# A change to a kernel

A Trainium2 kernel in raw Bass. Each change is traced through the code before it is run; then its result is given, and at the end why.

## The inputs

From the reference program:

~~~python
kernel_name = 'mk_decoder_postln_d2_seqx_r4_f333b7'
~~~

The reference program's inputs, by name, type and shape:

~~~text
x: float32 [4, 512, 512]
ctx_1024: float32 [4, 512, 256]
fside_BxSx2_0: float32 [4, 512, 2]
L0_attn_Wq: float32 [512, 512]
L0_attn_bq: float32 [512]
L0_attn_Wk: float32 [512, 512]
L0_attn_bk: float32 [512]
L0_attn_Wv: float32 [512, 512]
L0_attn_bv: float32 [512]
L0_attn_Wo: float32 [512, 512]
L0_attn_bo: float32 [512]
L0_xattn_Wq: float32 [128, 256]
L0_xattn_bq: float32 [128]
L0_xattn_Wk: float32 [128, 256]
L0_xattn_bk: float32 [128]
L0_ffn_down_w: float32 [512, 256]
L0_ffn_down_b: float32 [256]
L0_ffn_up_w: float32 [256, 512]
L0_ffn_up_b: float32 [512]
L0_ffn_router_w: float32 [512, 8]
L0_ffn_router_b: float32 [8]
L0_ffn_shared_w1: float32 [256, 256]
L0_ffn_shared_b1: float32 [256]
L0_ffn_shared_w2: float32 [256, 256]
L0_ffn_shared_b2: float32 [256]
L0_ffn_core_w: float32 [512, 512]
L0_ffn_core_b: float32 [512]
L0_ffn_e0_w1: float32 [256, 256]
L0_ffn_e0_b1: float32 [256]
L0_ffn_e0_w2: float32 [256, 256]
L0_ffn_e0_b2: float32 [256]
L0_ffn_e1_w1: float32 [256, 512]
L0_ffn_e1_b1: float32 [512]
L0_ffn_e1_w2: float32 [512, 256]
L0_ffn_e1_b2: float32 [256]
L0_ffn_e2_w1: float32 [256, 768]
L0_ffn_e2_b1: float32 [768]
L0_ffn_e2_w2: float32 [768, 256]
L0_ffn_e2_b2: float32 [256]
L0_ffn_e3_w1: float32 [256, 1024]
L0_ffn_e3_b1: float32 [1024]
L0_ffn_e3_w2: float32 [1024, 256]
L0_ffn_e3_b2: float32 [256]
L0_ffn_e4_w1: float32 [256, 256]
L0_ffn_e4_b1: float32 [256]
L0_ffn_e4_w2: float32 [256, 256]
L0_ffn_e4_b2: float32 [256]
L0_ffn_e5_w1: float32 [256, 512]
L0_ffn_e5_b1: float32 [512]
L0_ffn_e5_w2: float32 [512, 256]
L0_ffn_e5_b2: float32 [256]
L0_ffn_e6_w1: float32 [256, 768]
L0_ffn_e6_b1: float32 [768]
L0_ffn_e6_w2: float32 [768, 256]
L0_ffn_e6_b2: float32 [256]
L0_ffn_e7_w1: float32 [256, 1024]
L0_ffn_e7_b1: float32 [1024]
L0_ffn_e7_w2: float32 [1024, 256]
L0_ffn_e7_b2: float32 [256]
L1_attn_Wqkv: float32 [512, 3072]
L1_attn_Wo: float32 [2048, 512]
L1_xattn_Wq: float32 [512, 512]
L1_xattn_Wkv: float32 [256, 1024]
L1_xattn_Wout: float32 [512, 512]
L1_xattn_bout: float32 [512]
L1_ffn_w_gate: float32 [2048, 512]
L1_ffn_w_up: float32 [2048, 512]
L1_ffn_w_down: float32 [512, 2048]
~~~

## The kernel

This version passes the check below. Parts that the changes do not touch are left out, as marked.

~~~python
from contextlib import ExitStack
import concourse.bass as bass
import numpy as np
from concourse import mybir
F32 = mybir.dt.float32
F32R = mybir.dt.float32r
BF16 = mybir.dt.bfloat16
I32 = mybir.dt.int32
ACT = mybir.ActivationFunctionType
ALU = mybir.AluOpType
AX = mybir.AxisListType
P = 128
B, S, D = 4, 512, 512
NT = S // P
KD = D // P
CTX_D = 256
KC = CTX_D // P
LN_EPS = 1e-5
INNER = 2048
KI = INNER // P
# ... lines 21 to 26 stand in the diff
def chunked(w):
    return w.rearrange("(k p) n -> p k n", p=P)
def allocator(nc, ctx, stage):
    def sb(name, shape, dtype=F32):
        return ctx.enter_context(nc.sbuf_tensor(f"{stage}_{name}", shape, dtype))
    def sem(name):
        return ctx.enter_context(nc.semaphore(f"{stage}_{name}"))
# ... lines 34 to 36 left out
class Ring:
    def __init__(self, sem, name, size=2):
        self.full, self.free, self.size = sem(f"{name}_full"), sem(f"{name}_free"), size
def layernorm_tail(dve, st, b, row_bias, m, y_bank, mm_at, s):
    if row_bias is not None:
        dve.wait_ge(s.x_loaded, b * 16 + 16)
        for j in range(NT):
            dve.tensor_tensor(m.x_tok[:, b * NT + j, :], m.x_tok[:, b * NT + j, :], row_bias[:], ALU.add)
        dve.drain()
    for j in range(NT):
        dve.wait_ge(s.mm.full, mm_at(j) + 1)
        dve.tensor_tensor(m.x_tok[:, b * NT + j, :], y_bank(j), m.x_tok[:, b * NT + j, :], ALU.add).then_inc(s.mm.free, 1)
        dve.drain()
        tile_statistics(dve, st, j, m.x_tok[:, b * NT + j, :])
    layernorm(dve, st, b, m, s)
def tile_statistics(dve, st, j, rows):
    dve.bn_stats(st.stats[:, j, :], rows)
    dve.drain()
    dve.bn_aggr(st.mean_var[:, j, :], st.stats[:, j, :])
# ... lines 56 to 66 left out
    st = Names()
    st.stats, st.mean_var = sb("ln_stats", [P, NT, 6]), sb("ln_mean_var", [P, NT, 2])
    st.var_eps, st.rstd = sb("ln_var_eps", [P, NT]), sb("ln_rstd", [P, NT])
    return st
def turn_tile(pe, bank, rows, ident, blocks):
    for c in range(blocks):
        last = pe.transpose(bank[:, c * P:(c + 1) * P], rows[:, c * P:(c + 1) * P], ident)
    return last
def blocks_of(bank, n):
    return bank[:, 0:n * P].rearrange("p (c t) -> p c t", c=n)
def setup(nc, m):
    with ExitStack() as ctx:
        _, sem = allocator(nc, ctx, "setup")
# ... lines 80 to 88 left out
def self_attention_0(nc, m, x, Wq, bq, Wk, bk, Wv, bv, Wo, bo, packed, a):
    HEADS, HD = 8, 64
    SCALE = float(np.sqrt(8.0))
    TILES = HEADS * NT
    SLOTS = 6
    GROUP = P // HD
    GROUPS, GT = HEADS // GROUP, GROUP * NT
# ... lines 96 to 102 left out
    SC, TA, TV, MM = F0 + NT, TILES // 2, TILES // 2, 3 * KD + 2 * GROUPS + NT
    with ExitStack() as ctx:
        sb, sem = allocator(nc, ctx, "a0")
# ... lines 106 to 108 left out
        x_rows, x_cols = sb("x_rows", [P, NT, D]), sb("x_cols", [P, KD, S])
# ... lines 110 to 112 left out
        neg_max, row_sum, inv_sum = sb("neg_max", [P, TILES]), sb("row_sum", [P, TILES]), sb("inv_sum", [P, TILES])
        probs, products = sb("probs", [P, SLOTS, S]), sb("products", [P, S])
        turned = [sb(f"turned_{i}", [P, NT, S]) for i in range(TURNED - 2)] + [x_rows, x_cols]
        feats, feats_t = sb("feats", [P, NT, D]), x_cols
        st = norm_buffers(sb)
        sc, ta, tv, mm = m.banks[0:4], m.banks[4:5], m.banks[5:6], m.banks[6:8]
        s = Names()
        s.sc, s.ta, s.tv, s.mm = (Ring(sem, n, len(b)) for n, b in (("sc", sc), ("ta", ta), ("tv", tv), ("mm", mm)))
        s.x_loaded, s.max_ready = sem("x_loaded"), sem("max_ready")
        s.whole_ready, s.high_ready, s.high_done, s.low_done = (sem(n) for n in ("whole_ready", "high_ready", "high_done", "low_done"))
        s.var_ready, s.rstd_ready = sem("var_ready"), sem("rstd_ready")
# ... lines 124 to 256 left out
        def _(dve):
            with dve.Fori(0, B) as b:
                for g in range(3 * KD):
                    c = g % KD
                    if 1 <= g <= PARTS:
                        dve.wait_ge(s.high_ready, b * PARTS + g)
                        for u in range(2):
                            rows, head = slice(u * HD, (u + 1) * HD), 2 * ((g - 1) % KD) + u
# ... lines 265 to 282 left out
                for i in range(TILES + FEATS_LAG + 1):
# ... lines 284 to 299 left out
                    if at == 0 and 0 <= g < GROUPS:
                        n = 3 * KD + 2 * g + 1
                        sums = slice(g * GT, (g + 1) * GT)
                        dve.wait_ge(s.mm.full, b * MM + n + 1)
                        dve.reciprocal(inv_sum[:, sums], row_sum[:, sums])
                        dve.drain()
                        dve.tensor_tensor(feats[:, :, g * P:(g + 1) * P].rearrange("p j (h d) -> p j h d", h=GROUP),
                                          mm[n % 2].rearrange("p (j h d) -> p j h d", j=NT, h=GROUP),
                                          inv_sum[:, sums].rearrange("p (h j) -> p j h", h=GROUP).unsqueeze(3).to_broadcast([P, NT, GROUP, HD]),
                                          ALU.mult).then_inc(s.mm.free, 1)
                first = 3 * KD + 2 * GROUPS
                dve.wait_ge(w_out, 32)
                dve.wait_ge(x_tok_loaded, 16)
                layernorm_tail(dve, st, b, bo_row, m, lambda j: mm[(first + j) % 2],
                               lambda j: b * MM + first + j, s)
        @block.gpsimd
        def _(pool):
            layernorm_rstd(pool, st, 0, m, s)
# ... lines 318 to 344 stand in the diff
        def _(sp):
# ... lines 346 to 444 stand in the diff
            pool.memset(next_w.w2[:, ALL:, :], 0.0)
            pool.memset(zeros[:], 0.0).then_inc(zeros_made, 1)
            pool.wait_ge(zeros_made, 2)
# ... lines 448 to 454 stand in the diff
HID = [256, 512, 768, 1024, 256, 512, 768, 1024]
EXPERTS, LATENT, TOP_K = len(HID), 256, 2
# ... lines 457 to 467 left out
TILES = SPARE + 1
# ... lines 469 to 475 left out
FIRST = KL * LATENT
# ... lines 477 to 497 left out
    sb, sem = allocator(nc, ctx, "ew")
# ... lines 499 to 507 left out
def load_moe_weights(pool, w, a):
# ... lines 509 to 520 left out
    for e in range(EXPERTS):
        at = slice(CHUNK0[e], CHUNK0[e] + CHUNKS[e])
# ... lines 523 to 530 stand in the diff
    ROUND = 1.5 * 2.0 ** 23
    T = B * NT
    HALVES = NT // 2
    ROWS = KL * TOKENS
    TURN = [SPARE] + list(range(SPARE))
    AHEAD, SLOTS, RETURNED = 4, 3, 8
    LATER = 2
# ... lines 538 to 546 stand in the diff
                      + [("down", b, g) for g in range(KL)] + [("shared", b - 1, h) for h in range(HALVES) if b > 0]]
                     + [("core", 0), ("core", 1)] + [("wide", B - 1, c) for c in range(KL)] + [("core", 2), ("core", 3)]
                     + [("shared", B - 1, h) for h in range(HALVES)] + [("core", t) for t in range(EARLY, T)]
                     + [("base", h, j) for h in range(2) for j in range(NT)] + [("item", i) for i in range(ITEMS)] + [("up", t) for t in range(T)])
    with ExitStack() as ctx:
        sb, sem = allocator(nc, ctx, "moe")
        acc = sb("acc", [P, TILES, ROWS])
        gx = acc[:, 0:T, :].rearrange("p (b k) t -> p b k t", b=B)
        gh_rows = acc[:, T:T + T // 2, :].rearrange("p t (j d) -> p (t j) d", j=SUB)
        turned = w.w2[:].rearrange("p (t j) d -> p t (j d)", j=SUB)
        gb1 = w.w2[:, ALL:ALL + CHOSEN * STRIP // LATENT, :].rearrange("p o d -> p (o d)").rearrange("p (k c) -> p k c", c=STRIP)
        x_cols = sb("x_cols", [P, KD, S])
# ... lines 559 to 570 left out
        ones, below = sb("ones", [P, P]), sb("below", [P, P])
        others_of, adder = sb("others_of", [P, P]), sb("adder", [P, STRIP])
        cost, before = sb("cost", [P, EXPERTS]), sb("before", [P, EXPERTS, EXPERTS])
# ... lines 574 to 584 left out
        first, first_row = sb("first", [P, 2, EXPERTS]), sb("first_row", [P, EXPERTS])
# ... lines 586 to 589 left out
        s.full, s.free = [sem(n) for n in ("hc_full", "lg_full", "mm_full")], [sem(f"free_{i}") for i in range(8)]
# ... lines 591 to 600 left out
        first_raw = item[:, 1:3, 0:EIGHTH]
        ternary = w.down[:].rearrange("p k n -> p (k n)").bitcast(BF16).rearrange("p (i n) -> p i n", i=2)
        abs_sum, abs_total, inv_scale = sb("abs_sum", [P, WEIGHTS, EIGHTHS]), sb("abs_total", [P, WEIGHTS]), sb("inv_scale", [P, WEIGHTS])
        s.sum_in = [sem(f"sum_in_{i}") for i in range(2)]
        s.raw_in, s.ternary_out = [sem(f"raw_in_{i}") for i in range(2)], [sem(f"ternary_out_{i}") for i in range(2)]
        s.abs_summed, s.ternary_ready = sem("abs_summed"), sem("ternary_ready")
        s.x_now_ready, s.returned_used = sem("x_now_ready"), sem("returned_used")
        s.var_ready, s.rstd_ready = sem("var_ready"), sem("rstd_ready")
        block = ctx.enter_context(nc.Block())
        place, fills = {}, {}
        for ring, (first_bank, banks, at) in enumerate(((0, 2, hc_at), (2, 2, lg_at), (4, 4, mm_at))):
            for key, n in at.items():
                place[key], fills[key] = (first_bank + n % banks, n // banks), (s.full[ring], n + 1)
        def bank(key):
            return m.banks[place[key][0]]
        def filled(key):
            return fills[key]
        def room(key):
            i, use = place[key]
            return s.free[i], use + 1
# ... lines 621 to 623 left out
        def full(key):
            return fills[key][0]
        def free(key):
            return s.free[place[key][0]]
        def per_tile(v):
            return v.unsqueeze(2).to_broadcast([P, T, EXPERTS])
        def weight_rows(q):
            i, g = divmod(q, EIGHTHS)
            if i < 2:
                rows = D * INNER // EIGHTHS // D
                return a[("L1_ffn_w_gate", "L1_ffn_w_up")[i]][g * rows:(g + 1) * rows, :].rearrange("(o p) n -> p o n", p=P)
            return a["L1_ffn_w_down"][g // 2 * P:(g // 2 + 1) * P, g % 2 * EIGHTH:(g % 2 + 1) * EIGHTH].rearrange("p (o n) -> p o n", n=D)
        @block.sync
        def _(sp):
# ... lines 638 to 647 stand in the diff
                if i >= SLOTS:
                    sp.wait_ge(*filled(("hidden", i - SLOTS)))
                sp.dma_start(item[:, i % SLOTS, 0:FIRST], source[:, 0:FIRST]).then_inc(s.first_in[i % SLOTS], 16)
                if i >= SLOTS:
                    sp.wait_ge(*filled(("item", i - SLOTS)))
                sp.dma_start(item[:, i % SLOTS, FIRST:], source[:, FIRST:]).then_inc(s.second_in[i % SLOTS], 16)
            def load_rows(n):
                if n >= AHEAD:
                    sp.wait_ge(*emptied(("turn", n - AHEAD)))
                at = TURN[n] * TOKENS
                sp.dma_start(rows_in[:, n % AHEAD, :].rearrange("p (j d) -> p j d", j=SUB),
                             packed.sorted[at:at + TOKENS, :].rearrange("(j p) d -> p j d", p=P)).then_inc(s.rows_in[n % AHEAD], 16)
            def store_tile(t):
# ... lines 661 to 669 stand in the diff
                load_rows(n)
            stored = 0
            for i in range(SLOTS, ITEMS):
                if i + AHEAD < TILES:
                    load_rows(i + AHEAD)
                load_item(i)
                if (stored + 1) * max(PAIRS) + SLOTS <= i:
# ... lines 677 to 681 left out
        def _(pe):
# ... lines 683 to 685 left out
            def turn_x(b):
                for j in range(NT):
                    pe.wait_ge(*room(("x", b, j)))
                    turn_tile(pe, bank(("x", b, j)), m.x_tok[:, b * NT + j, :], m.ident[:], KD).then_inc(full(("x", b, j)), 1)
# ... lines 690 to 759 left out
            pe.wait_ge(*room("rank"))
            pe.matmul(bank("rank")[:, 0:(T + 1) * EXPERTS], ones[:], counts[0][:, PAD - 1:, :].rearrange("p t e -> p (t e)"),
                      start=True, stop=False, skip_group_check=True)
            pe.matmul(bank("rank")[:, 0:T * EXPERTS], below[:], chosen[:].rearrange("p t e -> p (t e)"),
# ... lines 764 to 767 left out
            for t in range(EARLY, T):
                core(t)
            pe.wait_ge(s.gate_ready, 1)
            pe.wait_ge(*room("gates"))
            for t in range(T):
                b, j = divmod(t, NT)
# ... lines 774 to 783 stand in the diff
                g = k % (P // STRIP)
                last = pe.matmul(bank("const")[g * STRIP:(g + 1) * STRIP, 0:LATENT], gb1[:, k, :], w.w2[:, k, :],
# ... lines 786 to 788 left out
            pe.wait_ge(*room("sum"))
            pe.matmul(bank("sum")[:, 0:LATENT], others_of[:], u, start=True, stop=False)
            pe.matmul(bank("sum")[:, 0:LATENT], ones[0:EXPERTS, :], w.b2[:], start=False, stop=True).then_inc(full("sum"), 1)
            pe.wait_ge(*emptied("sum"))
            pe.wait_ge(*emptied("gates"))
            for h in range(2):
                for j in range(NT):
                    pe.wait_ge(*room(("base", h, j)))
                for n in range(2):
                    for j in range(NT):
                        rows = slice(j * STRIP, j * STRIP + EXPERTS)
# ... lines 800 to 821 left out
            def output(i):
                weight = item[:, i % SLOTS, KL * LATENT:2 * KL * LATENT].rearrange("p (c n) -> p c n", c=2)
                pe.wait_ge(s.second_in[i % SLOTS], (i // SLOTS + 1) * 16)
                pe.wait_ge(*emptied(("hidden", i)))
                pe.wait_ge(*room(("item", i)))
# ... lines 827 to 832 left out
            for n in range(AHEAD):
                turn_rows(n)
            hidden(0)
# ... lines 836 to 841 stand in the diff
            for t in range(T):
                pe.wait_ge(s.returned_used, (t + 1) * TOP_K)
                pe.wait_ge(*room(("sums", t)))
                turn_tile(pe, bank(("sums", t)), base[:, t, :], m.ident[:], KL).then_inc(full(("sums", t)), 1)
                pe.wait_ge(*emptied(("sums", t)))
                pe.wait_ge(*room(("up", t)))
# ... lines 848 to 851 left out
        def _(act):
# ... lines 853 to 856 left out
            def copy_rows(b):
                for h in range(HALVES):
                    act.wait_ge(*filled(("rows", b, h)))
# ... lines 860 to 914 left out
        def _(dve):
# ... lines 916 to 933 left out
            def add_magnitudes(first, count):
                for q in range(first, first + count):
                    dve.wait_ge(s.sum_in[q % 2], (q // 2 + 1) * 16)
                    dve.tensor_reduce(abs_sum[:, q // EIGHTHS, q % EIGHTHS:q % EIGHTHS + 1], first_raw[:, q % 2, :], AX.X, ALU.add,
                                      apply_absolute_value=True).then_inc(s.abs_summed, 1)
            def add_core(t):
                x = m.x_tok[:, t, :]
                dve.wait_ge(*filled(("core", t)))
                dve.tensor_tensor(x, bank(("core", t)), x, ALU.add).then_inc(free(("core", t)), 1)
            for b in range(B):
                for j in range(NT):
                    dve.wait_ge(*filled(("x", b, j)))
# ... lines 946 to 963 stand in the diff
            dve.tensor_reduce(top, logit[:], AX.X, ALU.max)
            dve.drain()
            dve.tensor_tensor(logit[:], logit[:], per_tile(top), ALU.subtract).then_inc(s.logit_ready, 1)
            dve.wait_ge(s.exp_ready, 1)
            dve.tensor_reduce(total, prob[:], AX.X, ALU.add)
            dve.drain()
            dve.reciprocal(total, total)
# ... lines 971 to 1072 left out
            dve.reciprocal(g1, den)
# ... lines 1074 to 1076 left out
            dve.drain()
            dve.tensor_tensor(sel2[:], sel2[:], per_tile(g2), ALU.mult)
            dve.drain()
# ... lines 1080 to 1085 stand in the diff
            dve.wait_ge(*filled("sum"))
            dve.tensor_copy(rest, bank("sum")[:, 0:LATENT]).then_inc(free("sum"), 1)
            for h in range(2):
                for j in range(NT):
                    rows = base[:].rearrange("p (h n j) d -> p h n j d", h=2, n=2)[:, h, :, j, :]
                    dve.wait_ge(*filled(("base", h, j)))
                    dve.tensor_tensor(rows, bank(("base", h, j)).rearrange("p (n d) -> p n d", n=2), rows, ALU.add).then_inc(free(("base", h, j)), 1)
            def keep_turned(n):
                dve.wait_ge(*filled(("turn", n)))
                dve.tensor_copy(turned[:, TURN[n], :], bank(("turn", n))).then_inc(free(("turn", n)), 1)
            def weight_scales():
                dve.wait_ge(*filled("scale"))
# ... lines 1098 to 1106 stand in the diff
                dve.wait_ge(s.raw_in[slot], (q // 2 + 1) * 16)
                dve.tensor_scalar(raw[:, slot, :], raw[:, slot, :], inv_scale[:, i:i + 1], ROUND_INT, ALU.mult, ALU.add)
                dve.drain()
                if q >= 2:
                    dve.wait_ge(s.ternary_out[slot], q // 2 * 16)
# ... lines 1112 to 1118 stand in the diff
            for i in range(ITEMS):
                if i + AHEAD < TILES:
                    keep_turned(i + AHEAD)
                tile = dve.value_load(which[i:i + 1, 0:1], min_val=0, max_val=SPARE)
                to = acc[:, bass.ds(tile, 1), :].rearrange("p o n -> p (o n)")
                dve.wait_ge(s.acc_clear, min(i + 2, TILES))
# ... lines 1125 to 1130 stand in the diff
            def combine(t):
                for n, g in enumerate((g1, g2)):
# ... lines 1133 to 1137 left out
            def finish(t):
                b, j = divmod(t, NT)
                x = m.x_tok[:, t, :]
# ... lines 1141 to 1144 left out
                if j == NT - 1:
                    dve.drain()
                    dve.tensor_scalar(norm[b % 2].var_eps[:], norm[b % 2].mean_var[:, :, 1], LN_EPS, None, ALU.add).then_inc(s.var_ready, 1)
            def normalise(b):
                st = norm[b % 2]
                dve.wait_ge(s.rstd_ready, b + 1)
                for j in range(NT):
                    x = m.x_tok[:, b * NT + j, :]
                    dve.tensor_scalar(x, x, st.mean_var[:, j, 0:1], st.rstd[:, j:j + 1], ALU.subtract, ALU.mult)
# ... lines 1154 to 1227 left out
def self_attention_1(nc, m, tables_in, Wqkv, Wo):
    SCALE = HD1 ** -0.5
    TILES, GROUP = HEADS1 * NT, HEADS1 // KV_HEADS1
# ... lines 1231 to 1233 left out
    SLOTS = 5
    Q0, K0, V0 = 0, HEADS1 * HD1, (HEADS1 + KV_HEADS1) * HD1
    OUTS = [(0, HALF_HEADS), (HALF_HEADS, HEADS1 - 4), (HEADS1 - 4, HEADS1 - 2), (HEADS1 - 2, HEADS1)]
    FIRST = [("key", 0), ("key", 1), ("v", 0), ("key", 2), ("v", 1), ("key", 3), ("query", 0)]
# ... lines 1238 to 1241 left out
    plan, mm_at, banks = [], {piece: i for i, piece in enumerate(FIRST)}, len(FIRST)
# ... lines 1243 to 1266 left out
    SC, TA, MM = NT + TILES, TILES, banks
    with ExitStack() as ctx:
        sb, sem = allocator(nc, ctx, "a1")
# ... lines 1270 to 1275 left out
        neg_max, row_sum, inv_sum = sb("neg_max", [P, TILES]), sb("row_sum", [P, TILES]), sb("inv_sum", [P, TILES])
        probs = sb("probs", [P, SLOTS, S])
        x_rows = probs[:, 0:NT, :]
        probs_t = sb("probs_t", [P, 2, NT, S])
# ... lines 1280 to 1282 left out
        st, neg_mean, shift = norm_buffers(sb), sb("neg_mean", [P, NT]), sb("shift", [P, NT])
        s = Names()
        s.x_loaded, s.max_ready, s.inv_ready, s.probs_ready, s.made = (sem(n) for n in ("x_loaded", "max_ready", "inv_ready", "probs_ready", "made"))
        s.var_ready, s.rstd_ready = sem("var_ready"), sem("rstd_ready")
# ... lines 1287 to 1289 left out
        sc, ta, mm = m.banks[0:4], m.banks[4:6], m.banks[6:8]
        s.sc, s.ta, s.mm = (Ring(sem, n, len(b)) for n, b in (("sc", sc), ("ta", ta), ("mm", mm)))
# ... lines 1292 to 1313 left out
        def _(pe):
            for ring in (s.sc, s.ta, s.mm):
                pe.sem_inc(ring.free, ring.size)
            def turn_x(b):
                pe.wait_ge(s.x_loaded, b * 16 + 16)
                for j in range(NT):
                    pe.wait_ge(s.sc.free, b * SC + j + 1)
                    turn_tile(pe, sc[j], x_rows[:, j, :], m.ident[:], KD).then_inc(s.sc.full, 1)
            def batch(b, last_one):
                def project(p):
                    g = bank_of(p)
                    pe.wait_ge(s.mm.free, b * MM + g + 1)
                    if p < KV_HEADS1:
                        pe.wait_ge(s.key_low_ready, b * KV_HEADS1 + p + 1)
                    else:
                        pe.wait_ge(s.query_low_ready, b * HEADS1 + p - KV_HEADS1 + 1)
                    n = 0
                    for k in range(KD):
                        for weight, x in ((w_high, x_high), (w_high, x_low), (w_low, x_high)):
                            last = pe.matmul(mm[g % 2], weight[:, p % 2, k, :], x[:, k, :], start=n == 0, stop=n == 3 * KD - 1)
                            n += 1
                    last.then_inc(s.mm.full, 1)
# ... lines 1336 to 1351 left out
                for step in plan:
                    for kind, n in step:
# ... lines 1354 to 1380 left out
                        elif kind == "out":
                            pe.wait_ge(w_out, 16)
                            o, j = divmod(n, NT)
                            first, end = OUTS[o]
# ... lines 1385 to 1393 left out
        def _(act):
            def split(b, p):
                if p >= 2:
                    act.wait_ge(s.mm.full, b * MM + bank_of(p - 2) + 1)
                first = of_split(p)
# ... lines 1399 to 1406 left out
            def batch(b, last_one):
# ... lines 1408 to 1416 left out
                for step in plan:
# ... lines 1418 to 1425 left out
                    for kind, n in step:
# ... lines 1427 to 1434 left out
                        if kind == "scores" and n > 0 or kind == "turn" and n == TILES - TURN_LAG:
# ... lines 1436 to 1438 left out
                            act.activation(probs[:, i % SLOTS, 0:t1], probs[:, i % SLOTS, 0:t1], ACT.Copy,
                                           scale=inv_sum[:, i:i + 1]).then_inc(s.probs_ready, 1)
# ... lines 1441 to 1564 left out
def cross_attention_1(nc, m, ctx_in, pos_in, Wq, Wkv, Wout, bout):
    HEADS, HD, PARTS = 32, 16, 4
    ROWS = HD * PARTS
    UNITS, UH = 2 * B, HEADS // 2
    UD = UH * HD
    PAIRS = UH // 2
    GROUP, COLS = 4, 32
    GROUPS = UH // GROUP
    STEPS = PAIRS * NT
    GS = STEPS // GROUPS
# ... lines 1575 to 1578 left out
    PADS, PW = 2, PAIRS // 2
# ... lines 1580 to 1718 left out
        sb, sem = allocator(nc, ctx, "x1")
        wq, wkv, wout = sb("wq", [P, KD, D]), sb("wkv", [P, KC, 2 * D]), sb("wout", [P, KD, D])
        bout_row = sb("bout_row", [P, D])
        x_cols, c_rows, c_cols = sb("x_cols", [P, KD, S]), sb("c_rows", [P, 2, CTX_D]), sb("c_cols", [P, KC, S])
# ... lines 1723 to 1732 left out
        neg_max, inv_sum = sb("neg_max", [P, 2, NT, GROUP]), sb("inv_sum", [P, 2, NT, GROUP])
        shift, shift_rows = sb("shift", [P, NT, GROUP, 2], F32R), sb("shift_rows", [2 * GROUP, S], F32R)
        st = norm_buffers(sb)
# ... lines 1736 to 1739 left out
        s.x_biased, s.c_loaded, s.made, s.ident_ready = sem("x_biased"), sem("c_loaded"), sem("made"), sem("ident_ready")
# ... lines 1741 to 1744 left out
        s.var_ready, s.rstd_ready = sem("var_ready"), sem("rstd_ready")
# ... lines 1746 to 2113 left out
def ternary_weights(nc, m, w, row, packed):
# ... lines 2115 to 2117 left out
    TILES = D * INNER // (P * 4 * P)
    BANKS = TILES // PARTS
    with ExitStack() as ctx:
        sb, sem = allocator(nc, ctx, "tw")
# ... lines 2122 to 2124 left out
        full = [sem("even_full"), sem("odd_full")]
        free = [sem("even_free"), sem("odd_free")]
# ... lines 2127 to 2133 left out
        def bank(n):
            return m.banks[n % 8].bitcast(BF16)
# ... lines 2136 to 2166 left out
def ternary_ffn(nc, m, packed, out):
    COLS = INNER // 512
    LAST = B * NT - 1
    with ExitStack() as ctx:
        sb, sem = allocator(nc, ctx, "tf")
# ... lines 2172 to 2174 left out
        w.down, w.scale = sb("down", [P, KI, D], BF16), m.scale
# ... lines 2176 to 2182 left out
        st = norm_buffers(sb)
        s = Names()
        s.tq, s.ga, s.up, s.mm = (Ring(sem, n) for n in ("tq", "ga", "up", "mm"))
        s.steps_ready, s.x_shifted = sem("steps_ready"), sem("x_shifted")
        s.made, s.x_ready, s.h_top, s.h_shifted, s.h_ready = (sem(n) for n in ("made", "x_ready", "h_top", "h_shifted", "h_ready"))
        s.var_ready, s.rstd_ready, s.x_done, s.stored, s.ident_made = (sem(n) for n in ("var_ready", "rstd_ready", "x_done", "stored", "ident_made"))
        tq, ga, up, mm = m.banks[0:2], m.banks[2:4], m.banks[4:6], m.banks[6:8]
# ... lines 2190 to 2200 left out
        def _(sp):
            rows = out.rearrange("b (j p) d -> p (b j) d", p=P)
# ... lines 2203 to 2207 left out
        def _(pe):
            def turn_x(t, slot):
                n, bank = x_bank(t), tq[x_bank(t) % 2]
                pe.wait_ge(s.x_ready, t + 1)
                pe.wait_ge(s.tq.free, n + 1)
                turn_tile(pe, bank.bitcast(BF16), quant_x[:, slot, :], ident_b[:], KD).then_inc(s.tq.full, 1)
# ... lines 2214 to 2251 left out
        def _(act):
            def shift_x(t, slot):
                if t >= 2:
                    act.wait_ge(s.x_ready, t - 1)
                act.activation(shifted_x[:, slot, :], m.x_tok[:, t, :], ACT.Identity, bias=round_col[:],
                               scale=q.inv_x[:, t:t + 1]).then_inc(s.x_shifted, 1)
# ... lines 2258 to 2261 left out
            def step(t, slot):
                other = 1 - slot
                if 1 <= t <= LAST + 1:
                    act.wait_ge(s.h_top, t)
                    act.activation(shifted_h[:], inner[:, other, :], ACT.Identity, bias=round_col[:],
                                   scale=inv_h[:, other:other + 1]).then_inc(s.h_shifted, 1)
                if t <= LAST:
                    for c in range(COLS):
                        act.wait_ge(s.ga.full, t * COLS + c + 1)
                        act.activation(gated[:, slot, c * 512:(c + 1) * 512], ga[c % 2], ACT.Silu,
                                       scale=step_gate[:, t:t + 1]).then_inc(s.ga.free, 1)
# ... lines 2273 to 2288 left out
        def _(dve):
# ... lines 2290 to 2300 left out
            def step(t, slot):
# ... lines 2302 to 2328 left out
                if t >= 2:
                    dve.wait_ge(s.rstd_ready, t - 2 + 1)
                    dve.tensor_scalar(x, x, st.mean_var[:, slot, 0:1], st.rstd[:, at], ALU.subtract, ALU.mult).then_inc(s.x_done, 1)
            dve.tensor_copy(ident_b[:], m.ident[:]).then_inc(s.ident_made, 1)
            dve.tensor_scalar(step_gate[:], q.step_x[:], w.scale[:, 0:1], None, ALU.mult)
            dve.tensor_scalar(step_up[:], q.step_x[:], w.scale[:, 1:2], None, ALU.mult).then_inc(s.steps_ready, 1)
# ... lines 2335 to 2338 left out
        def _(pool):
            def step(t, slot):
                at = slice(slot, slot + 1)
                if t >= 2:
                    pool.wait_ge(s.var_ready, t - 2 + 1)
                    pool.tensor_tensor(st.rstd[:, at], st.var_eps[:, at], m.minus_half[:, at], ALU.pow).then_inc(s.rstd_ready, 1)
            pool.memset(round_col[:], ROUND_INT).then_inc(s.made, 1)
            pipeline(pool, step)
def program(nc, a, out):
    with ExitStack() as ctx:
# ... lines 2349 to 2355 stand in the diff
            return [a[f"{stage}_{n}"] for n in names]
        setup(nc, m)
# ... lines 2358 to 2378 left out
~~~

## The check

Each version is built for the chip and then run in the instruction-level simulator with its race detector on. The run must end, and the outputs must be finite and agree with the reference within bounds. A version can fail by a data race, a semaphore race, a deadlock, NaN or inf, wrong values, a read of memory that it has not written, or a refusal by the build. The simulator fills memory that was never written with NaN and refuses most reads of bytes that still belong to an earlier tile.

## Change 1, to the kernel above

~~~diff
--- before.py
+++ after.py
@@ -21,6 +21,7 @@
 QUANT_EPS = 1e-5
 ROUND_INT = 1.5 * 2.0 ** 23
 WEIGHTS, EIGHTHS = 3, 8
+SCALES = 4
 EIGHTH = D * INNER // P // EIGHTHS
 def columns(v):
     return v.rearrange("(c p) -> p c", p=P)
@@ -318,27 +319,31 @@
             pack_experts(pool, packed, a)
             with pool.Fori(1, B) as b:
                 layernorm_rstd(pool, st, b, m, s)
+def numbered(keys):
+    return {key: n for n, key in enumerate(keys)}
 def cross_attention_0(nc, m, ctx_in, Wq, bq, Wk, bk, next_w, packed, a):
     DQ = 128
-    TA, TV, MM = 2 * NT + NT // 2, NT // 2, 2 + NT
-    TA0 = 1
+    ta_at = numbered([("x", 0, j) for j in range(NT)] + ["w"] + [("c", 0, j) for j in range(NT)]
+                     + [key for b in range(B) for key in [("c", b + 1, j) for j in range(NT) if b + 1 < B] + [("x", b + 1, j) for j in range(NT) if b + 1 < B]
+                        + [("probs", b, i) for i in range(NT)]])
+    mm_at = numbered([("qk", 0, g) for g in range(2)]
+                     + [key for b in range(B) for key in [("qk", b + 1, g) for g in range(2) if b + 1 < B] + [("out", b, j) for j in range(NT)]])
     with ExitStack() as ctx:
         sb, sem = allocator(nc, ctx, "x0")
         w_rows, w_cols = sb("w_rows", [P, 2, CTX_D]), sb("w_cols", [P, 2, KC, DQ])
         b_col = sb("b_col", [P, 2])
-        c_rows, c_cols = sb("c_rows", [P, NT, CTX_D]), sb("c_cols", [P, KC, S])
-        x_rows, x_cols = sb("x_rows", [P, NT, D]), sb("x_cols", [P, KD, S])
-        qk_cols = sb("qk_cols", [P, 2, S])
+        c_rows, c_cols = sb("c_rows", [P, B, NT, CTX_D]), sb("c_cols", [P, KC, S])
+        x_cols, qk_cols = sb("x_cols", [P, 2, KD, S]), sb("qk_cols", [P, 2, S])
         neg_max, row_sum, inv_sum = sb("neg_max", [P, NT]), sb("row_sum", [P, NT]), sb("inv_sum", [P, NT])
-        probs, probs_t = sb("probs", [P, NT, S]), sb("probs_t", [P, NT, S])
+        probs, probs_t = sb("probs", [P, 2, NT, S]), sb("probs_t", [P, NT, S])
         zeros, zeros_made = sb("zeros", [P, LATENT]), sem("zeros_made")
         st = norm_buffers(sb)
+        sc, ta, mm = m.banks[0:4], m.banks[4:6], m.banks[6:8]
         s = Names()
-        s.sc, s.ta, s.tv, s.mm = (Ring(sem, n) for n in ("sc", "ta", "tv", "mm"))
-        s.x_loaded, s.c_loaded, s.w_loaded = sem("x_loaded"), sem("c_loaded"), sem("w_loaded")
+        s.sc, s.ta, s.mm = (Ring(sem, n, len(banks)) for n, banks in (("sc", sc), ("ta", ta), ("mm", mm)))
+        s.c_loaded, s.w_loaded = [sem(f"c_loaded_{b}") for b in range(B)], sem("w_loaded")
         s.max_ready, s.probs_ready = sem("max_ready"), sem("probs_ready")
         s.var_ready, s.rstd_ready = sem("var_ready"), sem("rstd_ready")
-        sc, ta, tv, mm = m.banks[0:2], m.banks[2:4], m.banks[4:6], m.banks[6:8]
         m.spent_later = range(zeros_made.num, s.rstd_ready.num + 1)
         block = ctx.enter_context(nc.Block())
         @block.sync
@@ -346,99 +351,156 @@
             for n, (w, bias) in enumerate(((Wq, bq), (Wk, bk))):
                 sp.dma_start(w_rows[:, n, :], w).then_inc(s.w_loaded, 16)
                 sp.dma_start(b_col[:, n:n + 1], columns(bias), allow_slow_non_contiguous=True).then_inc(s.w_loaded, 16)
-            with sp.Fori(0, B) as b:
-                sp.wait_ge(s.ta.free, b * TA + s.ta.size)
-                sp.dma_start(c_rows[:], ctx_in[bass.ds(b, 1), :, :].rearrange("o (j p) d -> p (o j) d", p=P)) \
-                  .then_inc(s.c_loaded, 16)
-                sp.dma_start(x_rows[:], m.x_tok[:, bass.ds(b * NT, NT), :]).then_inc(s.x_loaded, 16)
+            for b in range(B):
+                sp.dma_start(c_rows[:, b], ctx_in[b].rearrange("(j p) d -> p j d", p=P)).then_inc(s.c_loaded[b], 16)
         @block.tensor
         def _(pe):
-            for ring in (s.sc, s.ta, s.tv, s.mm):
+            for ring in (s.sc, s.ta, s.mm):
                 pe.sem_inc(ring.free, ring.size)
-            pe.wait_ge(s.w_loaded, 64)
-            for n in range(2):
-                last = turn_tile(pe, ta[0][:, n * CTX_D:(n + 1) * CTX_D], w_rows[:, n, :], m.ident[:], KC)
-            last.then_inc(s.ta.full, 1)
-            with pe.Fori(0, B) as b:
-                pe.wait_ge(s.c_loaded, b * 16 + 16)
+            def turn_x(b):
                 for j in range(NT):
-                    pe.wait_ge(s.ta.free, b * TA + TA0 + j + 1)
-                    turn_tile(pe, ta[(TA0 + j) % 2], c_rows[:, j, :], m.ident[:], KC).then_inc(s.ta.full, 1)
-                pe.wait_ge(s.ta.free, b * TA + s.ta.size + TA0 + NT)
+                    n = ta_at["x", b, j]
+                    pe.wait_ge(s.ta.free, n + 1)
+                    turn_tile(pe, ta[n % 2], m.x_tok[:, b * NT + j, :], m.ident[:], KD).then_inc(s.ta.full, 1)
+            def turn_context(b):
+                pe.wait_ge(s.c_loaded[b], 16)
+                for j in range(NT):
+                    n = ta_at["c", b, j]
+                    pe.wait_ge(s.ta.free, n + 1)
+                    turn_tile(pe, ta[n % 2], c_rows[:, b, j, :], m.ident[:], KC).then_inc(s.ta.full, 1)
+            def project(b):
+                pe.wait_ge(s.ta.free, s.ta.size + ta_at["c", b, NT - 1] + 1)
                 for g in range(2):
-                    pe.wait_ge(s.mm.free, b * MM + g + 1)
+                    n = mm_at["qk", b, g]
+                    pe.wait_ge(s.mm.free, n + 1)
                     for k in range(KC):
-                        last = pe.matmul(mm[g], w_cols[:, g, k, :], c_cols[:, k, :], start=k == 0, stop=k == KC - 1)
+                        last = pe.matmul(mm[n % 2], w_cols[:, g, k, :], c_cols[:, k, :], start=k == 0, stop=k == KC - 1)
                     last.then_inc(s.mm.full, 1)
-                pe.wait_ge(s.x_loaded, b * 16 + 16)
-                for j in range(NT):
-                    n = TA0 + NT + j
-                    pe.wait_ge(s.ta.free, b * TA + n + 1)
-                    turn_tile(pe, ta[n % 2], x_rows[:, j, :], m.ident[:], KD).then_inc(s.ta.full, 1)
-                pe.wait_ge(s.mm.free, b * MM + s.mm.size + 2)
+            def scores(b):
+                pe.wait_ge(s.mm.free, s.mm.size + mm_at["qk", b, 1] + 1)
                 for i in range(NT):
                     pe.wait_ge(s.sc.free, b * NT + i + 1)
-                    pe.matmul(sc[i % 2], qk_cols[:, 0, i * P:(i + 1) * P], qk_cols[:, 1, :],
-                              start=True, stop=True).then_inc(s.sc.full, 1)
+                    pe.matmul(sc[i], qk_cols[:, 0, i * P:(i + 1) * P], qk_cols[:, 1, :], start=True, stop=True).then_inc(s.sc.full, 1)
+            def turn_probs(b):
                 for i in range(NT):
+                    n = ta_at["probs", b, i]
                     pe.wait_ge(s.probs_ready, b * NT + i + 1)
-                    if i % 2 == 0:
-                        n = TA0 + 2 * NT + i // 2
-                        pe.wait_ge(s.ta.free, b * TA + n + 1)
-                        turn_tile(pe, ta[n % 2], probs[:, i, :], m.ident[:], NT).then_inc(s.ta.full, 1)
-                    else:
-                        pe.wait_ge(s.tv.free, b * TV + i // 2 + 1)
-                        turn_tile(pe, tv[i // 2], probs[:, i, :], m.ident[:], NT).then_inc(s.tv.full, 1)
-                pe.wait_ge(s.ta.free, b * TA + s.ta.size + TA0 + TA)
-                pe.wait_ge(s.tv.free, b * TV + s.tv.size + TV)
+                    pe.wait_ge(s.ta.free, n + 1)
+                    turn_tile(pe, ta[n % 2], probs[:, b % 2, i, :], m.ident[:], NT).then_inc(s.ta.full, 1)
+            def mix(b):
+                pe.wait_ge(s.ta.free, s.ta.size + ta_at["probs", b, NT - 1] + 1)
                 for j in range(NT):
-                    g = 2 + j
-                    pe.wait_ge(s.mm.free, b * MM + g + 1)
+                    n = mm_at["out", b, j]
+                    pe.wait_ge(s.mm.free, n + 1)
                     for c in range(NT):
-                        last = pe.matmul(mm[g % 2], x_cols[:, c, j * P:(j + 1) * P], probs_t[:, c, :],
+                        last = pe.matmul(mm[n % 2], x_cols[:, b % 2, c, j * P:(j + 1) * P], probs_t[:, c, :],
                                          start=c == 0, stop=c == NT - 1)
                     last.then_inc(s.mm.full, 1)
+            turn_x(0)
+            pe.wait_ge(s.w_loaded, 64)
+            pe.wait_ge(s.ta.free, ta_at["w"] + 1)
+            for n in range(2):
+                last = turn_tile(pe, ta[ta_at["w"] % 2][:, n * CTX_D:(n + 1) * CTX_D], w_rows[:, n, :], m.ident[:], KC)
+            last.then_inc(s.ta.full, 1)
+            turn_context(0)
+            project(0)
+            scores(0)
+            for b in range(B):
+                if b + 1 < B:
+                    turn_context(b + 1)
+                    project(b + 1)
+                    turn_x(b + 1)
+                    scores(b + 1)
+                turn_probs(b)
+                mix(b)
         @block.scalar
         def _(act):
-            act.wait_ge(s.ta.full, 1)
-            act.copy(w_cols[:].rearrange("p n k d -> p (n k d)"), ta[0]).then_inc(s.ta.free, 1)
-            with act.Fori(0, B) as b:
+            def copy_x(b):
                 for j in range(NT):
-                    act.wait_ge(s.ta.full, b * TA + TA0 + j + 1)
-                    act.copy(c_cols[:, :, j * P:(j + 1) * P], blocks_of(ta[(TA0 + j) % 2], KC)).then_inc(s.ta.free, 1)
+                    n = ta_at["x", b, j]
+                    act.wait_ge(s.ta.full, n + 1)
+                    if b >= 2:
+                        act.wait_ge(s.mm.full, mm_at["out", b - 2, NT - 1] + 1)
+                    act.copy(x_cols[:, b % 2, :, j * P:(j + 1) * P], blocks_of(ta[n % 2], KD)).then_inc(s.ta.free, 1)
+            def copy_context(b):
                 for j in range(NT):
-                    n = TA0 + NT + j
-                    act.wait_ge(s.ta.full, b * TA + n + 1)
-                    act.copy(x_cols[:, :, j * P:(j + 1) * P], blocks_of(ta[n % 2], KD)).then_inc(s.ta.free, 1)
+                    n = ta_at["c", b, j]
+                    act.wait_ge(s.ta.full, n + 1)
+                    if b >= 1:
+                        act.wait_ge(s.mm.full, mm_at["qk", b - 1, 1] + 1)
+                    act.copy(c_cols[:, :, j * P:(j + 1) * P], blocks_of(ta[n % 2], KC)).then_inc(s.ta.free, 1)
+            def exponentials(b):
                 for i in range(NT):
                     act.wait_ge(s.max_ready, b * NT + i + 1)
-                    act.activation(probs[:, i, :], sc[i % 2], ACT.Exp, bias=neg_max[:, i:i + 1],
+                    if b >= 2:
+                        act.wait_ge(s.ta.full, ta_at["probs", b - 2, i] + 1)
+                    act.activation(probs[:, b % 2, i, :], sc[i], ACT.Exp, bias=neg_max[:, i:i + 1],
                                    accum_out=row_sum[:, i:i + 1]).then_inc(s.sc.free, 1)
-                for i in range(0, NT, 2):
-                    n = TA0 + 2 * NT + i // 2
-                    act.wait_ge(s.ta.full, b * TA + n + 1)
+            def copy_probs(b):
+                for i in range(NT):
+                    n = ta_at["probs", b, i]
+                    act.wait_ge(s.ta.full, n + 1)
+                    if b >= 1:
+                        act.wait_ge(s.mm.full, mm_at["out", b - 1, NT - 1] + 1)
                     act.copy(probs_t[:, :, i * P:(i + 1) * P], blocks_of(ta[n % 2], NT)).then_inc(s.ta.free, 1)
+            copy_x(0)
+            act.wait_ge(s.ta.full, ta_at["w"] + 1)
+            act.copy(w_cols[:].rearrange("p n k d -> p (n k d)"), ta[ta_at["w"] % 2]).then_inc(s.ta.free, 1)
+            copy_context(0)
+            exponentials(0)
+            for b in range(B):
+                if b + 1 < B:
+                    copy_context(b + 1)
+                    copy_x(b + 1)
+                copy_probs(b)
+                if b + 1 < B:
+                    exponentials(b + 1)
         @block.vector
         def _(dve):
-            with dve.Fori(0, B) as b:
+            dve.wait_ge(s.w_loaded, 64)
+            def bias_and_max(b):
                 for g in range(2):
-                    dve.wait_ge(s.mm.full, b * MM + g + 1)
-                    dve.tensor_scalar(qk_cols[:, g, :], mm[g], b_col[:, g:g + 1], None, ALU.add).then_inc(s.mm.free, 1)
-                for i in range(NT + 1):
-                    if i < NT:
-                        dve.wait_ge(s.sc.full, b * NT + i + 1)
-                        dve.tensor_reduce(neg_max[:, i:i + 1], sc[i % 2], AX.X, ALU.max, negate=True).then_inc(s.max_ready, 1)
-                    if i > 0:
-                        n = i - 1
-                        dve.wait_ge(s.sc.free, b * NT + s.sc.size + n + 1)
-                        dve.reciprocal(inv_sum[:, n:n + 1], row_sum[:, n:n + 1])
-                        dve.drain()
-                        dve.tensor_scalar(probs[:, n, :], probs[:, n, :], inv_sum[:, n:n + 1], None, ALU.mult) \
-                           .then_inc(s.probs_ready, 1)
-                for i in range(1, NT, 2):
-                    dve.wait_ge(s.tv.full, b * TV + i // 2 + 1)
-                    dve.tensor_copy(probs_t[:, :, i * P:(i + 1) * P], blocks_of(tv[i // 2], NT)).then_inc(s.tv.free, 1)
-                layernorm_tail(dve, st, b, None, m, lambda j: mm[j % 2], lambda j: b * MM + 2 + j, s)
+                    n = mm_at["qk", b, g]
+                    dve.wait_ge(s.mm.full, n + 1)
+                    if b >= 1:
+                        dve.wait_ge(s.sc.full, b * NT)
+                    dve.tensor_scalar(qk_cols[:, g, :], mm[n % 2], b_col[:, g:g + 1], None, ALU.add).then_inc(s.mm.free, 1)
+                for i in range(NT):
+                    dve.wait_ge(s.sc.full, b * NT + i + 1)
+                    dve.tensor_reduce(neg_max[:, i:i + 1], sc[i], AX.X, ALU.max, negate=True).then_inc(s.max_ready, 1)
+            def scale(b):
+                for i in range(NT):
+                    dve.wait_ge(s.sc.free, b * NT + s.sc.size + i + 1)
+                    dve.reciprocal(inv_sum[:, i:i + 1], row_sum[:, i:i + 1])
+                    dve.drain()
+                    dve.tensor_scalar(probs[:, b % 2, i, :], probs[:, b % 2, i, :], inv_sum[:, i:i + 1], None, ALU.mult) \
+                       .then_inc(s.probs_ready, 1)
+            def add_out(b):
+                for j in range(NT):
+                    n = mm_at["out", b, j]
+                    x = m.x_tok[:, b * NT + j, :]
+                    dve.wait_ge(s.mm.full, n + 1)
+                    dve.tensor_tensor(x, mm[n % 2], x, ALU.add).then_inc(s.mm.free, 1)
+                    dve.drain()
+                    tile_statistics(dve, st, j, x)
+                dve.drain()
+                dve.tensor_scalar(st.var_eps[:], st.mean_var[:, :, 1], LN_EPS, None, ALU.add).then_inc(s.var_ready, 1)
+            def normalise(b):
+                dve.wait_ge(s.rstd_ready, b + 1)
+                for j in range(NT):
+                    x = m.x_tok[:, b * NT + j, :]
+                    dve.tensor_scalar(x, x, st.mean_var[:, j, 0:1], st.rstd[:, j:j + 1], ALU.subtract, ALU.mult)
+            bias_and_max(0)
+            scale(0)
+            for b in range(B):
+                if b + 1 < B:
+                    bias_and_max(b + 1)
+                if b > 0:
+                    normalise(b - 1)
+                if b + 1 < B:
+                    scale(b + 1)
+                add_out(b)
+            normalise(B - 1)
         @block.gpsimd
         def _(pool):
             pool.memset(next_w.router[:], 0.0).then_inc(zeros_made, 1)
@@ -448,7 +510,7 @@
             load_moe_weights(pool, next_w, a)
             pool.dma_start(packed.sorted.rearrange("(t p) d -> p t d", p=P), zeros[:].unsqueeze(1).to_broadcast([P, SUB * TILES, LATENT])) \
                 .then_inc(packed.cleared, 16)
-            with pool.Fori(0, B) as b:
+            for b in range(B):
                 layernorm_rstd(pool, st, b, m, s)
             pool.wait_ge(packed.cleared, 16)
 STRIP = 32
@@ -523,8 +585,6 @@
         load(w.w2[:, at, :], chunked(of(f"e{e}_w2")))
         load(w.b1[:, at], columns(of(f"e{e}_b1")), allow_slow_non_contiguous=True)
         load(w.b2[e:e + 1, :], of(f"e{e}_b2").partition_broadcast(1))
-def numbered(keys):
-    return {key: n for n, key in enumerate(keys)}
 def mixture_of_experts(nc, m, w, packed, a):
     SHARED_WEIGHT = 0.1
     COST = [float(np.float32(COST_LAMBDA) * np.float32(2 * LATENT * h)) for h in HID]
@@ -538,9 +598,12 @@
     EIGHTHS_ALL = WEIGHTS * EIGHTHS
     QUANT_FROM, QUANT_EVERY = 3, 3
     EARLY, PAD = 4, T // 2 + 1
+    SUMS_LATE = T - EARLY
+    SUMS_EARLY = EIGHTHS_ALL - SUMS_LATE
+    EACH = SUMS_EARLY // B
     hc_at = numbered([key for b in range(B) for key in [("x", b, j) for j in range(NT)] + [("rows", b - 1, h) for h in range(HALVES) if b > 0]]
-                     + [("rows", B - 1, h) for h in range(HALVES)] + ["gates", "scale"]
-                     + [("turn", n) for n in range(TILES)] + [("sums", t) for t in range(T)])
+                     + [("rows", B - 1, h) for h in range(HALVES)] + ["gates"]
+                     + [("turn", n) for n in range(AHEAD + 1)] + ["scale"] + [("turn", n) for n in range(AHEAD + 1, TILES)] + [("sums", t) for t in range(T)])
     lg_at = numbered([(kind, b) for b in range(B) for kind in ("router", "logits")] + ["rank", "const", "sum"]
                      + [("hidden", i) for i in range(ITEMS)])
     mm_at = numbered([key for b in range(B) for key in [("wide", b - 1, c) for c in range(KL) if b > 0]
@@ -638,10 +701,11 @@
             sp.sem_clear(m.setup_made)
             sp.sem_clear(m.spent)
             sp.sem_clear(m.spent_later)
-            for q in range(EIGHTHS_ALL):
-                if q >= 2:
-                    sp.wait_ge(s.abs_summed, q - 1)
-                sp.dma_start(first_raw[:, q % 2, :].rearrange("p (o n) -> p o n", n=D), weight_rows(q)).then_inc(s.sum_in[q % 2], 16)
+            def load_sums(first, end):
+                for q in range(first, end):
+                    if q >= 2:
+                        sp.wait_ge(s.abs_summed, q - 1)
+                    sp.dma_start(first_raw[:, q % 2, :].rearrange("p (o n) -> p o n", n=D), weight_rows(q)).then_inc(s.sum_in[q % 2], 16)
             def load_item(i):
                 pair = sp.value_load(which[i:i + 1, 1:2], min_val=0, max_val=PAIR0[EXPERTS] - 1)
                 source = packed.items[bass.ds(pair, 1)].rearrange("o p n -> p (o n)")
@@ -661,9 +725,13 @@
                 sp.wait_ge(*emptied(("item", min((t + 1) * max(PAIRS), ITEMS) - 1)))
                 sp.dma_start(packed.mixed[t * TOKENS:(t + 1) * TOKENS, :].rearrange("(j p) d -> p j d", p=P),
                              acc[:, t, :].rearrange("p (j d) -> p j d", j=SUB)).then_inc(s.stored, 16)
+            load_sums(0, SUMS_EARLY)
             sp.wait_ge(packed.items_in, ITEM_LOADS)
             sp.wait_ge(s.which_ready, 1)
-            for i in range(SLOTS):
+            load_item(0)
+            load_sums(SUMS_EARLY, EIGHTHS_ALL)
+            sp.wait_ge(s.abs_summed, EIGHTHS_ALL)
+            for i in range(1, SLOTS):
                 load_item(i)
             sp.wait_ge(s.scattered, TOP_K * T * 16)
             for n in range(AHEAD + SLOTS):
@@ -774,10 +842,6 @@
                 last = pe.matmul(bank("gates")[j * STRIP:j * STRIP + EXPERTS, b * P:(b + 1) * P], gate[:, t, :], m.ident[:],
                                  start=True, stop=True, tile_position=(0, j * STRIP))
             last.then_inc(full("gates"), 1)
-            pe.wait_ge(s.abs_summed, EIGHTHS_ALL)
-            pe.wait_ge(*room("scale"))
-            pe.matmul(bank("scale")[:, 0:EIGHTHS_ALL], ones[:], abs_sum[:].rearrange("p i g -> p (i g)"),
-                      start=True, stop=True).then_inc(full("scale"), 1)
             pe.wait_ge(s.gb1_ready, EXPERTS)
             pe.wait_ge(*room("const"))
             for k in range(CHOSEN):
@@ -836,6 +900,11 @@
             for i in range(ITEMS):
                 if i + AHEAD < TILES:
                     turn_rows(i + AHEAD)
+                if i == 0:
+                    pe.wait_ge(s.abs_summed, EIGHTHS_ALL)
+                    pe.wait_ge(*room("scale"))
+                    pe.matmul(bank("scale")[:, 0:EIGHTHS_ALL], ones[:], abs_sum[:].rearrange("p i g -> p (i g)"),
+                              start=True, stop=True).then_inc(full("scale"), 1)
                 if i + 1 < ITEMS:
                     hidden(i + 1)
                 output(i)
@@ -946,18 +1015,17 @@
                     if b > 0 and j == 0:
                         dve.wait_ge(*filled(("down", b - 1, KL - 1)))
                     dve.tensor_copy(x_cols[:, :, j * P:(j + 1) * P], blocks_of(bank(("x", b, j)), KD)).then_inc(s.x_cols_ready, 1)
-                add_magnitudes(b * 6, 2)
+                add_magnitudes(b * EACH, 1)
                 dve.wait_ge(*filled(("router", b)))
                 dve.tensor_copy(logit_parts, bank(("router", b))).then_inc(free(("router", b)), 1)
-                add_magnitudes(b * 6 + 2, 2)
+                add_magnitudes(b * EACH + 1, 1)
                 dve.wait_ge(*filled(("logits", b)))
                 bias = w.router_b[:].unsqueeze(1).to_broadcast([P, NT, EXPERTS])
                 dve.tensor_tensor(logit[:, b * NT:(b + 1) * NT, :], bank(("logits", b))[:, 0:NT * EXPERTS].rearrange("p (j e) -> p j e", j=NT), bias,
                                   ALU.add).then_inc(free(("logits", b)), 1)
-                add_magnitudes(b * 6 + 4, 1)
                 if b > 0:
                     add_shared(b - 1)
-                add_magnitudes(b * 6 + 5, 1)
+                add_magnitudes(b * EACH + 2, EACH - 2)
             dve.drain()
             dve.tensor_tensor(logit[:], logit[:], cost[:].unsqueeze(1).to_broadcast([P, T, EXPERTS]), ALU.subtract)
             dve.drain()
@@ -1080,6 +1148,7 @@
             dve.tensor_tensor(gate[:], sel1[:], sel2[:], ALU.add).then_inc(s.gate_ready, 1)
             for t in range(EARLY, T):
                 add_core(t)
+                add_magnitudes(SUMS_EARLY + t - EARLY, 1)
             dve.wait_ge(*filled("const"))
             dve.tensor_copy(u, bank("const")[:, 0:LATENT]).then_inc(s.rows_ready, 1)
             dve.drain().then_inc(free("const"), 1)
@@ -1098,9 +1167,9 @@
                 dve.tensor_reduce(abs_total[:], bank("scale")[:, 0:EIGHTHS_ALL].rearrange("p (i g) -> p i g", i=WEIGHTS), AX.X, ALU.add) \
                    .then_inc(free("scale"), 1)
                 dve.drain()
-                dve.tensor_scalar(m.scale[:], abs_total[:], 1.0 / (D * INNER), QUANT_EPS, ALU.mult, ALU.add)
+                dve.tensor_scalar(m.scale[:, 0:WEIGHTS], abs_total[:], 1.0 / (D * INNER), QUANT_EPS, ALU.mult, ALU.add)
                 dve.drain()
-                dve.reciprocal(inv_scale[:], m.scale[:])
+                dve.reciprocal(inv_scale[:], m.scale[:, 0:WEIGHTS])
                 dve.drain()
             def make_ternary(q):
                 slot, i = q % 2, q // EIGHTHS
@@ -1112,7 +1181,6 @@
                 dve.tensor_scalar(ternary[:, slot, :], raw[:, slot, :], ROUND_INT, 1.0, ALU.subtract, ALU.min)
                 dve.drain()
                 dve.tensor_scalar(ternary[:, slot, :], ternary[:, slot, :], -1.0, None, ALU.max).then_inc(s.ternary_ready, 1)
-            weight_scales()
             dve.wait_ge(s.which_ready, 1)
             for n in range(AHEAD):
                 keep_turned(n)
@@ -1125,6 +1193,8 @@
                 dve.wait_ge(*filled(("item", i)))
                 dve.drain()
                 dve.tensor_tensor(to, bank(("item", i)), to, ALU.add).then_inc(free(("item", i)), 1)
+                if i == QUANT_FROM - 1:
+                    weight_scales()
                 q, late = divmod(i - QUANT_FROM, QUANT_EVERY)
                 if late == 0 and 0 <= q < EIGHTHS_ALL:
                     make_ternary(q)
@@ -2349,7 +2419,7 @@
         sb, _ = allocator(nc, ctx, "all")
         m = Names()
         m.x_tok, m.ident, m.minus_half = sb("x_tok", [P, B * NT, D]), sb("ident", [P, P]), sb("minus_half", [P, NT])
-        m.scale = sb("scale", [P, WEIGHTS])
+        m.scale = sb("scale", [P, SCALES])
         m.psum = ctx.enter_context(nc.psum_tensor("bank", [P, 8, 512], F32))
         m.banks = [m.psum[:, i, :] for i in range(8)]
         def of(stage, *names):
~~~

### Trace

1. Hunks in diff order.
- Constants: `SCALES = 4` is added.
- `cross_attention_0`: static tables `ta_at` and `mm_at`; `c_rows` for all batches; `x_cols` and `probs` doubled; `x_rows` and ring `tv` gone; `sc` on banks 0-3, `ta` on 4-5, `mm` on 6-7; one `c_loaded` semaphore per batch; all engines unrolled and software-pipelined.
- Pool: `Fori` becomes `range`; `numbered` moves up.
- Mixture: `SUMS_LATE`, `SUMS_EARLY`, `EACH`; in `hc_at`, `"scale"` moves to after turn `AHEAD`.
- SP: magnitude loads are split around `load_item(0)`.
- PE: the scale matmul moves into the item loop at `i == 0`.
- DVE: magnitudes are redistributed; `weight_scales()` moves from before the item loop to the end of trip `i == QUANT_FROM - 1`.
- `m.scale` grows to four columns, of which three are used.

2. Ring `ta`. Keys are x0 0-3, w 4, c0 5-8, c1 9-12, x1 13-16, probs0 17-20. PE issues `turn_x(0)`, w, `turn_context(0)`, then per b context(b+1), x(b+1), probs(b). ACT copies in the same order. Key n waits `s.ta.free` at n+1 with two initial credits, so key 4 needs three copies, ending with key 2, its bank's last user. Orders and counts agree.

3. Ring `mm`. qk0 is 0-1, qk1 2-3, out0 4-7, qk2 8-9. PE fills in that order. DVE empties with `bias_and_max(0)`, `bias_and_max(1)`, `add_out(0)`, `bias_and_max(2)`. Can the pipeline lock? At b=0 DVE's `scale(1)` needs `exponentials(1)`, which follows `copy_probs(0)` on ACT. That needs `turn_probs(0)` on PE, whose `probs_ready` came from `scale(0)`. `mix(0)` may stall after two outputs, but nothing in that chain needs it. At b=1, `project(2)` needs banks freed by `add_out(0)`, already earlier on DVE. The last trip skips the b+1 work. No cycle here.

4. Buffer reuse in that stage.
- `x_cols[b % 2]` is rewritten after `mm.full` of out(b-2, 3).
- `c_cols` is rewritten after qk(b-1, 1).
- `qk_cols` is rewritten after `s.sc.full` reaches `b * NT`.
- `probs` is rewritten after `ta.full` for probs(b-2, i), and `probs_t` after out(b-1, 3).
- `neg_max` for b+1 follows `scale(b)`, which waited for every exponential of b. `row_sum` for b+1 is written only after `max_ready`, itself after `scale(b)`.
- `add_out(b)` writes `x_tok` after a matmul that follows `turn_x(b)`; the PSUM and TensorE text of the Trainium skill says matmuls complete in program order.
- `normalise(b - 1)` waits `rstd_ready` at b, before `add_out(b)` rewrites `mean_var` or `var_eps`.
Each of these reuses is ordered.

5. Semaphores. `m.spent_later` spans `zeros_made` to `rstd_ready`. Before: 1 + 8 + 3 + 2 + 2 = 16. After: 1 + 6 + 5 + 2 + 2 = 16. Each context DMA has its own semaphore, so 16 means its data has landed. The four `w_loaded` DMAs are waited for together at 64, and DVE now waits too before `b_col`. Sound.

6. Space: `c_rows` +12 KiB, `x_rows` -8, `x_cols` +8, `probs` +8, so +20 KiB per partition. The stage's own buffers come to roughly 70 KiB. The live expert weights are in left-out lines, so no total can be formed.

7. Magnitudes. T = 16, EARLY = 4, so SUMS_LATE = 12, SUMS_EARLY = 12, EACH = 3. DVE takes 0, 1, 2 for b=0 and 9, 10, 11 for b=3, then 12 to 23 beside cores 4 to 15. SP loads 0-11, then item 0 into slot 0, then 12-23 into slots 1 and 2 (`first_raw`), and waits 24 before items 1 and 2 overwrite those slots. SP needs `which_ready` before load 12; its producer is in left-out lines. The printed DVE code after the core loop does not produce it, so no cycle is visible there.

8. The scale columns: `m.scale[:, 0:WEIGHTS]` is written and read with matching widths. Printed later uses, `w.scale[:, 0:1]` and `[:, 1:2]`, read written columns.

9. Ring `hc`, two banks (`(0, 2, hc_at)`). x keys: 16. rows keys: 6 + 2. So gates = 24, turn 0-4 = 25-29, scale = 30, turn 5 = 31, turn 6 = 32. PE issues turns 0-3, `hidden(0)`, then at i=0 turn 4 and scale, at i=1 turn 5, at i=2 turn 6. Fill order matches the table. Does the consumer order match as well?

10. DVE runs `keep_turned(0..3)`, then i=0: `keep_turned(4)` and item 0; i=1: `keep_turned(5)` and item 1; i=2: `keep_turned(6)` first, item 2, and only then `if i == QUANT_FROM - 1: weight_scales()`, with QUANT_FROM = 3. So the scale bank, entry 30, is emptied after entries 31 and 32 are consumed. Only two banks exist.

11. Numbers. Scale is bank 30 % 2 = 0, use 15. Turn 6 is bank 32 % 2 = 0, use 16. `room(("turn", 6))` is `s.free[0]` at 17: one initial credit plus the frees of uses 0 to 15, scale included. That last free is only `.then_inc(free("scale"), 1)` inside `weight_scales()`. DVE at i=2 stands at `dve.wait_ge(*filled(("turn", 6)))`, that is `s.full[0]` at 33, and the 33rd increment is turn 6 itself. PE waits for DVE's scale reduce; DVE waits for PE's turn 6.

12. Can the guard skip it? `if i + AHEAD < TILES` with i=2 asks 6 < TILES. `acc[:, T:T + T // 2, :]` needs TILES of at least 24, so the trip is taken. Does another engine free the scale bank? The only printed reader and free is in `weight_scales`. The body of `turn_rows` is left out; other printed fills take `pe.wait_ge(*room(...))` first. Were it missing there, turn 2 would overwrite turn 0's bank unordered with DVE's read of it, which would be a race instead.

13. Does the old order escape? There `weight_scales()` preceded every `keep_turned`, and "scale" came before turn 0, so the bank was freed in ring order. The new placement suits the table for PE but not for DVE; the free needed at i=2 comes one wait too late.

14. Weighing: the rebuilt attention stage holds on the printed lines. The ring inversion in the mixture is met on every schedule, since it depends only on program order and two banks. PE should stop before turn 6, DVE at `keep_turned(6)`, SP and the rest behind them. The forecast is a deadlock. The remaining doubt is the unseen body of `turn_rows`, where a missing wait would give a race.

Verdict before the run: it deadlocks (chance of passing: 4 in 100).

### Result

The version deadlocked.

~~~text
DeadlockException: Deadlock detected!
simulate(): machine quiescent with 14 timeline(s) still parked — deadlock:
  Core 0: PE waits for ACT, ACT waits for PE.
  The program has branches, so an instruction said to be still to come may never run.
  Core 0: PE is stuck at I-4917 (Matmult, kernel.py:873): moe_free_0 (Sem144) is 16 and must be >= 17. ACT I-8154 (TensorCopy, kernel.py:982) would add 1, but comes 672 instructions after I-6443, where ACT is stuck; 17 more instructions would add to it.
  Core 0: ACT is stuck at I-6443 (EventSemaphore, just before kernel.py:973): moe_lg_full (Sem142) is 14 and must be >= 15. PE I-4927 (Matmult, kernel.py:883) would add 1, but comes 8 instructions after I-4917, where PE is stuck; 75 more instructions would add to it.
  Core 0: PL is stuck at I-10632 (DMACopy, kernel.py:1270): moe_ternary_ready (Sem194) is 0 and must be >= 1. DVE I-8608 (TensorScalarPtr, kernel.py:1183) would add 1, but comes 26 instructions after I-8555, where DVE is stuck; 23 more instructions would add to it.
  C
~~~

## Trying a fix

Steps 10 and 11 found it: PE's `moe_free_0`, 16 where 17 is needed, is turn 6 awaiting the scale bank; ACT's `moe_lg_full` at 15 is `hidden(3)` behind it. The message is cut before DVE. `weight_scales()` must precede `keep_turned(AHEAD + 1)`, matching PE and the table.

~~~diff
--- before.py
+++ after.py
@@ -1194,5 +1194,5 @@
                 dve.drain()
                 dve.tensor_tensor(to, bank(("item", i)), to, ALU.add).then_inc(free(("item", i)), 1)
-                if i == QUANT_FROM - 1:
+                if i == 0:
                     weight_scales()
                 q, late = divmod(i - QUANT_FROM, QUANT_EVERY)
~~~

DVE now empties entry 30 after turn 4 and before turn 5, as `hc_at` orders. PE issues the scale matmul before `output(0)`, so DVE's wait for item 0 cannot block it. Its free is the seventeenth count on `free_0`, which opens turn 6. `inv_scale` is still ready before `make_ternary(0)` at i=3. No count or space total changes. Later item, ternary and final stages have not been reached in this version, so a hidden second fault is the remaining doubt. Chance of passing: 88 in 100.

The patched version passed the check.

The run confirms that freeing the scale bank in trip 0 ends the deadlock; the patched version was not run on a chip. The patch cures the fault and gives up only the later trip for `weight_scales()`. The cause's "must precede `keep_turned(AHEAD + 1)`" is too strict: turn 5 uses the other bank, so only `keep_turned(6)` has to follow. Trip 1 would also do, as would moving `"scale"` and PE's matmul later.

## Why change 1 failed

The deciding rule comes from the code: a ring's consumer must free an entry before it waits for the next entry of the same bank. The message names a PE–ACT pair because it lists a later ACT copy that also adds to the semaphore. Before the change, PE filled the scale entry before it filled any turn, and DVE emptied it before it emptied any turn, which kept the rule. The printed waits would hang a chip too (not run).

The trace in hindsight. Steps 9 to 11 decided it, and they hold.

Step 12 rested on the left-out body of `turn_rows`; the PE stop confirms the wait there and rules out the race. The initial credit was also unprinted and fits. Step 6's space doubt is settled by the patched version, which built and passed. Step 7's unseen producer of `which_ready` did not block, as PE reached trip 2.

To carry over. When an entry of a PSUM ring is moved in the fill order, check the consumer's order against it: with two banks, the entry must be freed before its consumer waits for the entry two places later, which reuses its bank.
